# A change to a kernel

A Trainium2 kernel in raw Bass. Each change is traced through the code before it is run; then its result is given, and at the end why.

## The inputs

From the reference program:

~~~python
kernel_name = 'mk_adaln_ffn_d2_seqx_r4_bd82c9'
~~~

The reference program's inputs, by name, type and shape:

~~~text
x: float32 [64, 64, 1024]
cond_128: float32 [64, 128]
fside_S_0: float32 [64]
L0_cond_weight: float32 [64, 16, 9]
L0_cond_c_weight: float32 [64, 128]
L0_ffn_W_base: float32 [1024, 1024]
L0_ffn_b_base: float32 [1024]
L0_ffn_W_router: float32 [8, 1024]
L0_ffn_lora_A: float32 [8, 16, 1024]
L0_ffn_lora_B: float32 [8, 1024, 16]
L1_cond_W0: float32 [128, 128]
L1_cond_b0: float32 [128]
L1_cond_W1: float32 [128, 128]
L1_cond_b1: float32 [128]
L1_cond_W2: float32 [128, 8]
L1_cond_b2: float32 [8]
L1_cond_weight: float32 [8, 64, 64, 1]
L1_cond_bias_k: float32 [8, 64]
L1_ffn_W_base: float32 [1024, 1024]
L1_ffn_b_base: float32 [1024]
L1_ffn_W_gate: float32 [8, 1024]
L1_ffn_W_thr: float32 [1024]
L1_ffn_b_thr: float32 [1]
L1_ffn_A_w: float32 [8, 16, 1024]
L1_ffn_B_w: float32 [8, 1024, 16]
~~~

## The kernel

This version passes the check below. Parts that the changes do not touch are left out, as marked.

~~~python
from contextlib import ExitStack
import concourse.bass as bass
from concourse import mybir
F32 = mybir.dt.float32
F16 = mybir.dt.float16
ALU = mybir.AluOpType
ACT = mybir.ActivationFunctionType
AX = mybir.AxisListType
P = 128
NB, CH, L = 64, 64, 1024
D = CH * 2
TILES = NB // 2
KT = L // P
PH = 8
NGRP, CG, TAPS = 4, 16, 9
NNG = 2 * NGRP
BLK = L // PH + 1
BLKP = BLK + 1
EXP, RANK = 8, 16
ER = EXP * RANK
CD, HID, NK = 128, 128, 8
# ... lines 22 to 28 stand in the diff
S_HW = 2.0 / S_W
PSUM0 = 1.0 / (S_CONV * S_W)
PSUM1 = 1.0 / S_W
TINY = 1.1754944e-38
MAX_THR = 0.125
def wait(eng, sem, n):
    if isinstance(n, int) and n <= 0:
        return
    eng.wait_ge(sem, n)
class Step:
    def __init__(self, j, off, known=None):
        self.j, self.off, self.known = j, off, known
    def tile(self, d=0):
        return self.known[self.off + d] if self.known else self.j * 2 + self.off + d
    def pair(self, d=0):
        return self.j + (self.off + d) // 2
    def slot(self, d=0):
        return (self.off + d) % 2
    def there(self, d=0):
        return self.known is not None or 0 <= self.tile(d) < TILES
    def is_tile(self, n, d=0):
        return self.known is None and self.tile(d) == n
def pipeline(eng, body, loop_to, reach):
# ... lines 52 to 54 left out
    with eng.Fori(2, loop_to) as j:
        known = {n: j * 2 + n for n in range(reach[0], reach[1] + 1)}
        for count in known.values():
            eng.compute_val(count)
        for off in (0, 1):
            body(Step(j, off, known))
    for j in range(loop_to, TILES // 2 + 1):
        for off in (0, 1):
            body(Step(j, off))
def adaln_ffn(nc, x, emb_t, fside, conv_w, cw_t, w_l0, lora_b0, b_l0, mlp_w0, mlp_b0, mlp_w1,
              mlp_b1, mlp_w2, mlp_b2, kern_w, kern_b, w_l1, lora_b1, b_l1, b_thr, out):
    with ExitStack() as ctx:
        def sb(name, shape, dt=F32, stack=ctx):
            return stack.enter_context(nc.sbuf_tensor(name, shape, dt))
        def sem(name):
            return ctx.enter_context(nc.semaphore(name))
        w0 = sb("w0", [P, KT, 2, WROW], F16)
        bh = [sb(f"b{i}h", [P, L], F16) for i in range(2)]
        bl = [sb(f"b{i}l", [P, L], F16) for i in range(2)]
        toep_h = sb("toep_h", [P, 2 * PH, CH], F16)
        toep_l = sb("toep_l", [P, 2 * PH, CH], F16)
# ... lines 76 to 81 stand in the diff
        tie = sb("tie", [P, EXP, EXP])
# ... lines 83 to 89 stand in the diff
        yh = sb("yh", [P, KT, D], F16)
        yl = sb("yl", [P, KT, D], F16)
        zh = sb("zh", [P, KT, D], F16)
        zl = sb("zl", [P, KT, D], F16)
        x1 = sb("x1", [P, 2, L])
        x1h = sb("x1h", [P, L], F16)
# ... lines 96 to 102 stand in the diff
        dif = sb("dif", [P, EXP, EXP])
        gtm = sb("gtm", [P, EXP, EXP])
        rank = sb("rank", [P, EXP])
        wsel = sb("wsel", [P, EXP])
        wsum = sb("wsum", [P, 2])
        wden = sb("wden", [P, 1])
        winv = sb("winv", [P, 2])
        thr = sb("thr", [P, 1])
        hw = sb("hw", [P, ER])
        hwh = sb("hwh", [P, D], F16)
        hwl = sb("hwl", [P, D], F16)
        with ExitStack() as pre:
            kw = sb("kw", [NK, CH, CH], F32, pre)
            kb = sb("kb", [NK, CH], F32, pre)
            embt = sb("embt", [CD, NB], F32, pre)
# ... lines 118 to 124 stand in the diff
            mb0 = sb("mb0", [HID, 1], F32, pre)
            mb1 = sb("mb1", [HID, 1], F32, pre)
            mb2 = sb("mb2", [NB, NK], F32, pre)
            h1 = sb("h1", [HID, NB], F32, pre)
            h2 = sb("h2", [HID, NB], F32, pre)
            alg = sb("alg", [NB, NK], F32, pre)
            anm = sb("anm", [NB, 1], F32, pre)
            aex = sb("aex", [NB, NK], F32, pre)
            asum = sb("asum", [NB, 1], F32, pre)
            ainv = sb("ainv", [NB, 1], F32, pre)
            att = sb("att", [NB, NK], F32, pre)
            attt = sb("attt", [NK, NB], F32, pre)
        w1 = sb("w1", [P, KT, 2, WROW], F16)
        toep = x1[:, 0, :].rearrange("p (c o) -> p c o", o=CH)
        acc = [ctx.enter_context(nc.psum_tensor(f"acc{i}", [P, L], F32)) for i in range(2)]
        mix = ctx.enter_context(nc.psum_tensor("mix", [P, L], F32))
        gat = ctx.enter_context(nc.psum_tensor("gat", [P, HALF], F32))
        hwt = ctx.enter_context(nc.psum_tensor("hwt", [P, HALF], F32))
        s_zero = sem("s_zero")
        s_const = sem("s_const")
        s_toep = sem("s_toep")
# ... lines 146 to 154 left out
        s_bcast = sem("s_bcast")
        s_bcast_out = sem("s_bcast_out")
# ... lines 157 to 160 left out
        s_agg_out = sem("s_agg_out")
        s_stage = [sem(f"s_stage{i}") for i in range(STAGES)]
        s_split_h = sem("s_split_h")
        s_split_l = sem("s_split_l")
# ... lines 165 to 170 left out
        s_y32 = sem("s_y32")
# ... lines 172 to 179 left out
        s_hth = [sem("s_hth0"), sem("s_hth1")]
        s_htl = [sem("s_htl0"), sem("s_htl1")]
        s_acc = [sem("s_acc0"), sem("s_acc1")]
        s_x1 = sem("s_x1")
        s_x1h = sem("s_x1h")
        s_x1l = sem("s_x1l")
        s_x1b = sem("s_x1b")
        s_aggh = sem("s_aggh")
        s_aggl = sem("s_aggl")
        s_z = sem("s_z")
        s_z32 = sem("s_z32")
        s_zh = sem("s_zh")
        s_zl = sem("s_zl")
        s_o = sem("s_o")
        s_out = [sem(f"s_out{i}") for i in range(2)]
        def weights(src, dst, width):
            return [(src[:, k, :], dst[:, k, 0, 0:width], dst[:, k, 1, 0:width], width) for k in range(KT)]
        lora = [(b, bh[i][:, :], bl[i][:, :], L) for i, b in enumerate((lora_b0, lora_b1))]
        first, second = weights(w_l0, w0, L + G0W), weights(w_l1, w1, L + G1W)
# ... lines 199 to 209 stand in the diff
            return tab[:, bass.ds(n * D, D)] if not isinstance(n, int) else tab[:, n * D:(n + 1) * D]
        def agg_of(h, n):
            part = agg_t[h * CH:(h + 1) * CH, bass.ds(n, 1), :] if not isinstance(n, int) else \
                agg_t[h * CH:(h + 1) * CH, n:n + 1, :]
            return part.rearrange("p a o -> p (a o)")
        def rows(ap, n):
            return ap[bass.ds(n * D, D), :] if not isinstance(n, int) else ap[n * D:(n + 1) * D, :]
        block = ctx.enter_context(nc.Block())
        @block.sync
        def _(sp):
# ... lines 220 to 236 stand in the diff
                    wait(sp, s_o, s.tile(-1))
                if s.there(3) and not s.is_tile(1, 3):
                    wait(sp, s_xb, s.tile(2))
                if s.there(2):
                    wait(sp, s_xh, s.tile(3))
                    wait(sp, s_xl, s.tile(3))
                    wait(sp, s_conv, s.tile(1))
                    for g in range(NNG):
                        sp.dma_start(xp[:, s.slot(), g, :, :].rearrange("p h b -> p (h b)"),
                                     xs[g * CG:(g + 1) * CG, s.slot(), :, :, :]
                                     .rearrange("i f h b -> i f (h b)")).then_inc(s_xp[s.slot()], 16)
                if s.is_tile(-2):
                    for n in range(STAGES, LAYER0):
                        put_stage(n)
                if s.is_tile(-1):
                    for n in range(LAYER0, LAYER0 + 3):
                        put_stage(n)
                if s.is_tile(0):
                    for n in range(LAYER0 + 3, len(pieces)):
                        put_stage(n)
                if s.there(-2):
                    sp.dma_start(rows(out, s.tile(-2)), stage[:, s.slot(), 0:L]).then_inc(s_out[s.slot()], 16)
                if s.there(3) and not s.is_tile(1, 3):
                    load_x(s.slot(3), s.tile(3))
            pipeline(sp, body, TILES // 2 - 2, (-2, 4))
            for p in range(2):
                sp.wait_ge(s_out[p], 16 * TILES // 2)
        @block.gpsimd
        def _(pool):
            for dst, src in ((mw0[:, :], mlp_w0), (mb0[:, :], mlp_b0), (mw1[:, :], mlp_w1),
                             (mb1[:, :], mlp_b1), (mw2[:, :], mlp_w2),
                             (mb2[:, :], mlp_b2.partition_broadcast(NB))):
                pool.dma_start(dst, src).then_inc(s_mlp, 16)
            nc.gpsimd.memset(sel[:, :], 0.0).then_inc(s_const, 1)
            nc.gpsimd.memset(ident[:, :], 0.0).then_inc(s_const, 1)
            pool.wait_ge(s_const, 2)
            for h in range(2):
                nc.gpsimd.affine_select(out=sel[:, :], in_=sel[:, :], compare_op=ALU.not_equal, fill=1.0,
# ... lines 275 to 279 left out
            for dst, src in ((kb[:, :], kern_b), (kw[:, :, :], kern_w)):
                pool.dma_start(dst, src).then_inc(s_kern, 16)
            for dst, src in ((bthr, b_thr), (brow[0], b_l0), (brow[1], b_l1)):
                pool.dma_start(dst[:, :], src.partition_broadcast(P)).then_inc(s_rows, 16)
            nc.gpsimd.memset(tie[:, :, :], 0.0).then_inc(s_const, 1)
            nc.gpsimd.memset(aggh[:, :], 0.0).then_inc(s_const, 1)
            nc.gpsimd.memset(aggl[:, :], 0.0).then_inc(s_const, 1)
            pool.wait_ge(s_const, 6)
            nc.gpsimd.affine_select(out=tie[:, :, :], in_=tie[:, :, :], compare_op=ALU.is_ge, fill=-TINY,
                                    base=0, pattern=[[-1, EXP], [1, EXP]], channel_multiplier=0)\
                .then_inc(s_const, 1)
            def body(s):
                if s.there(0):
                    wait(pool, s_x1, s.tile(1))
                    wait(pool, s_x1h, s.tile(1))
                    wait(pool, s_x1l, s.tile(1))
                    if s.is_tile(0):
                        pool.wait_ge(s_rows, 16 * 3)
                    nc.gpsimd.tensor_tensor(x1[:, s.slot(), :], x1[:, s.slot(), :], brow[1][:, :], ALU.add)\
                        .then_inc(s_x1b, 1)
                if s.there(2):
                    wait(pool, s_x[s.slot()], (s.pair(2) + 1) * 16)
# ... lines 302 to 307 stand in the diff
        @block.scalar
        def _(act):
# ... lines 310 to 322 stand in the diff
                for q in range(2):
                    for e in range(2):
                        src = acc[1][q * CH:(q + 1) * CH, :].rearrange("p (o b) -> p b o", b=NB)
# ... lines 326 to 333 stand in the diff
                    wait(act, s_xp[s.slot()], (s.pair() + 1) * 16 * NNG)
                for n, (src, f0, f1, b0) in enumerate(by_phase(s.slot())):
                    a = nc.scalar.activation(xs[:, s.slot(), f0:f1, 0, b0:b0 + BLK - 1], src, ACT.Copy)
                a.then_inc(s_xh, 1)
            def prelude():
                act.wait_ge(s_mlp, 16 * 6)
                act.wait_ge(s_mlp_mm, 1)
                nc.scalar.activation(h1[:, :], hwt[:, 0:NB], ACT.Gelu, bias=mb0[:, 0:1]).then_inc(s_mlp_act, 1)
                act.wait_ge(s_toep, 16 * PH)
                nc.scalar.activation(toep_h[:, :, :], toep[:, :, :], ACT.Copy, scale=S_CONV).then_inc(s_toep_h, 1)
                act.wait_ge(s_mlp_mm, 2)
# ... lines 345 to 369 stand in the diff
                if s.there(0):
                    wait(act, s_ht[0], s.tile(1))
                    nc.scalar.activation(hwh[:, :], hwt[:, 0:D], ACT.Copy, scale=S_HW).then_inc(s_hth[0], 1)
                if s.there(1):
# ... lines 374 to 390 stand in the diff
                        act.wait_ge(s_const, 8)
                    else:
                        wait(act, s_z, s.tile(0))
                    for h in range(2):
                        a = nc.scalar.activation(aggh[h * CH:(h + 1) * CH, h * CH:(h + 1) * CH],
                                                 agg_of(h, s.tile()), ACT.Copy, scale=S_AGG)
                    a.then_inc(s_aggh, 1)
# ... lines 398 to 405 stand in the diff
                                         accum_out=wsum[:, 0:1]).then_inc(s_ex[1], 1)
                    nc.scalar.activation(wsum[:, 1:2], lg[:, EXP:EXP + 1], ACT.Exp, scale=-1.0,
                                         bias=nthr[:, 0:1]).then_inc(s_ex[1], 1)
                    wait(act, s_ht[1], s.tile(0))
                    nc.scalar.activation(hwh[:, :], hwt[:, 0:D], ACT.Copy, scale=S_HW).then_inc(s_hth[1], 1)
            pipeline(act, body, TILES // 2 - 1, (-1, 4))
        @block.vector
        def _(dve):
            def low(dst, full, high, scale, done):
# ... lines 415 to 423 stand in the diff
                if n == 0:
                    dve.wait_ge(s_cond, 16 * 3)
                    nc.vector.tensor_tensor(row32[:, n, :], gat[0:NB, 128:128 + CH], fsb[:, :], ALU.add)\
                        .then_inc(s_row, 1)
                else:
                    nc.vector.tensor_copy(row32[:, n, :], gat[0:NB, 128:128 + CH]).then_inc(s_row, 1)
                dve.wait_ge(s_row, 3 * n + 1)
                nc.vector.tensor_scalar(row16[0:NB, n, :], row32[:, n, :], scale, None, ALU.mult)\
                    .then_inc(s_row, 1)
# ... lines 433 to 439 stand in the diff
                nc.vector.tensor_tensor(alg[:, :], hwt[0:NB, 256:256 + NK], mb2[:, :], ALU.add)\
                    .then_inc(s_mlp_dve, 1)
# ... lines 442 to 456 stand in the diff
                wait(dve, s_xh, s.tile(3))
                for src, f0, f1, b0 in by_phase(s.slot()):
                    a = nc.vector.tensor_tensor(xs[:, s.slot(), f0:f1, 1, b0:b0 + BLK - 1], src,
                                                xs[:, s.slot(), f0:f1, 0, b0:b0 + BLK - 1], ALU.subtract)
                a.then_inc(s_xl, 1)
            DEPTH0, DEPTH1 = 6, 9
            def gate0(s):
                t0 = s.tile() * (DEPTH0 + DEPTH1) - DEPTH1
                if s.is_tile(0):
                    t0 = 0
                wait(dve, s_g[0], s.tile(1))
                nc.vector.tensor_scalar(lg[:, 0:EXP], gat[:, ER:ER + EXP], PSUM0, None, ALU.mult)\
                    .then_inc(s_dve, 1)
                dve.wait_ge(s_dve, t0 + 1)
                nc.vector.tensor_reduce(nmax[:, :], lg[:, 0:EXP], AX.X, ALU.max, negate=True)\
                    .then_inc(s_lg[0], 1)
                wait(dve, s_ex[0], s.tile(1))
                nc.vector.tensor_tensor(dif[:, :, :], ex[:, :].unsqueeze(1).broadcast_to([P, EXP, EXP]),
                                        ex[:, :].unsqueeze(2).broadcast_to([P, EXP, EXP]), ALU.subtract)\
                    .then_inc(s_dve, 1)
                if s.is_tile(0):
# ... lines 478 to 490 left out
            def weigh(i):
                nc.vector.scalar_tensor_tensor(
                    out=hw[:, :].rearrange("p (e r) -> p e r", e=EXP),
                    in0=gat[:, 0:ER].rearrange("p (e r) -> p e r", e=EXP), scalar=winv[:, 0:1],
                    in1=wsel[:, :].unsqueeze(2).broadcast_to([P, EXP, RANK]),
                    op0=ALU.mult, op1=ALU.mult).then_inc(s_hw[i], 1)
            def gate1(s):
                t0 = s.tile() * (DEPTH0 + DEPTH1) + DEPTH0 - DEPTH1
                if not s.there(0):
# ... lines 500 to 505 left out
                    .then_inc(s_lg[1], 1)
                wait(dve, s_ex[1], s.tile(0) * 2)
                nc.vector.tensor_scalar(wsum[:, 1:2], wsum[:, 1:2], 1.0, None, ALU.add).then_inc(s_dve, 1)
                dve.wait_ge(s_dve, t0 + 2)
                nc.vector.reciprocal(winv[:, :], wsum[:, :]).then_inc(s_dve, 1)
                dve.wait_ge(s_dve, t0 + 3)
                nc.vector.tensor_scalar(thr[:, :], winv[:, 1:2], MAX_THR, None, ALU.mult).then_inc(s_dve, 1)
                dve.wait_ge(s_dve, t0 + 4)
                nc.vector.tensor_scalar(rank[:, :], ex[:, :], winv[:, 0:1], thr[:, 0:1], ALU.mult,
                                        ALU.subtract).then_inc(s_dve, 1)
                dve.wait_ge(s_dve, t0 + 5)
                nc.vector.tensor_scalar(wsel[:, :], rank[:, :], 0.0, None, ALU.max).then_inc(s_dve, 1)
                dve.wait_ge(s_dve, t0 + 6)
                nc.vector.tensor_reduce(wden[:, :], wsel[:, :], AX.X, ALU.add).then_inc(s_dve, 1)
                dve.wait_ge(s_dve, t0 + 7)
                nc.vector.scalar_tensor_tensor(out=thr[:, :], in0=wden[:, :], scalar=0.0, in1=wden[:, :],
                                               op0=ALU.is_equal, op1=ALU.add).then_inc(s_dve, 1)
                dve.wait_ge(s_dve, t0 + 8)
                nc.vector.reciprocal(winv[:, 0:1], thr[:, :]).then_inc(s_dve, 1)
# ... lines 525 to 531 stand in the diff
                    nc.vector.scalar_tensor_tensor(
                        out=act32[:, :, :], in0=mix[:, :].rearrange("p (j n) -> p j n", n=D),
# ... lines 534 to 539 stand in the diff
                    if s.is_tile(2) or s.is_tile(3):
                        dve.wait_ge(s_split_l, 2 * LAYER0)
                    if s.there(-4):
                        wait(dve, s_out[s.slot()], s.pair(-2) * 16)
                    nc.vector.scalar_tensor_tensor(out=stage[:, s.slot(), 0:L], in0=acc[1][:, :], scalar=PSUM1,
                                                   in1=x1[:, s.slot(), :], op0=ALU.mult, op1=ALU.add)\
# ... lines 546 to 551 stand in the diff
                        .then_inc(s_zl, 1)
                if s.there(2) and not s.is_tile(1, 2):
                    split_x(s)
                if s.is_tile(-2):
                    prelude()
                if s.there(0):
                    wait(dve, s_hth[0], s.tile(1))
                    low(hwl[:, :], hwt[:, 0:D], hwh[:, :], S_HW, s_htl[0])
                if s.there(1):
                    wait(dve, s_conv, s.tile(2))
                    wait(dve, s_zl, s.tile(0))
                    nc.vector.tensor_tensor(
                        y_out, conv_out,
                        row_of(ctxb, s.tile(1)).rearrange("p (g o) -> p g o", g=NNG).unsqueeze(2)
                        .broadcast_to([P, NNG, PH, CG]), ALU.add).then_inc(s_y32, 1)
                    wait(dve, s_yh, s.tile(2))
# ... lines 568 to 574 stand in the diff
                if s.there(0):
                    wait(dve, s_acc[0], s.tile(1))
                    wait(dve, s_xb, s.tile(1))
                    wait(dve, s_o, s.tile(-1))
                    if s.is_tile(0):
                        dve.wait_ge(s_toep_l, 1)
                    nc.vector.scalar_tensor_tensor(out=x1[:, s.slot(), :], in0=acc[0][:, :], scalar=PSUM0,
                                                   in1=xb[:, s.slot(), :], op0=ALU.mult, op1=ALU.add)\
                        .then_inc(s_x1, 1)
                    wait(dve, s_aggh, s.tile(1))
                    for h in range(2):
                        a = nc.vector.scalar_tensor_tensor(
                            out=aggl[h * CH:(h + 1) * CH, h * CH:(h + 1) * CH], in0=agg_of(h, s.tile()),
                            scalar=S_AGG, in1=aggh[h * CH:(h + 1) * CH, h * CH:(h + 1) * CH],
                            op0=ALU.mult, op1=ALU.subtract)
                    a.then_inc(s_aggl, 1)
                    wait(dve, s_x1h, s.tile(1))
                    nc.vector.tensor_tensor(x1l[:, :], x1[:, s.slot(), :], x1h[:, :], ALU.subtract)\
                        .then_inc(s_x1l, 1)
                if s.is_tile(0):
                    for n in range(LAYER0 + 3, 2 * LAYER0):
                        split_low(n)
                if s.there(-1):
# ... lines 598 to 606 stand in the diff
            def gates(i, ah, al, width, k):
                for n, (a, w) in enumerate(((ah, 0), (ah, 1), (al, 0))):
                    m = nc.tensor.matmul(gat[:, 0:width], a[:, k, :], (w0, w1)[i][:, k, w, :][:, L:L + width],
                                         start=(k == 0 and n == 0), stop=(k == KT - 1 and n == 2))
                return m
            def base(i, ah, al, k):
                for n, (a, w) in enumerate(((ah, 0), (ah, 1), (al, 0))):
                    for h in range(2):
                        nc.tensor.matmul(acc[i][:, h * HALF:(h + 1) * HALF], a[:, k, :],
                                         (w0, w1)[i][:, k, w, :][:, h * HALF:(h + 1) * HALF],
                                         start=(k == 0 and n == 0), stop=False)
            def lora_b(i):
                for n, (a, w) in enumerate(((hwh, bh[i]), (hwh, bl[i]), (hwl, bh[i]))):
                    for h in range(2):
                        m = nc.tensor.matmul(acc[i][:, h * HALF:(h + 1) * HALF], a[:, :],
                                             w[:, h * HALF:(h + 1) * HALF], start=False, stop=(n == 2))
                m.then_inc(s_acc[i], 1)
            def turn_hw(i):
                nc.tensor.transpose(hwt[:, 0:D], hw[:, :], ident[:, :]).then_inc(s_ht[i], 1)
            def conv(s):
                for g in range(NNG):
                    c0 = (g % NGRP) * CG
                    for n, (part, band) in enumerate(((0, toep_h), (0, toep_l), (1, toep_h))):
                        for b in range(2):
                            m = nc.tensor.matmul(mix[:, g * P:(g + 1) * P],
                                                 xp[:, s.slot(1), g, part, b:b + P],
                                                 band[:, PH * b:PH * (b + 1), c0:c0 + CG],
                                                 start=(n == 0 and b == 0), stop=(n == 2 and b == 1))
                m.then_inc(s_conv, 1)
            def mixing():
                for j in range(KT):
                    for n, (a, w) in enumerate(((x1h, aggh), (x1h, aggl), (x1l, aggh))):
                        m = nc.tensor.matmul(mix[:, j * D:(j + 1) * D], a[:, j * P:(j + 1) * P], w[:, :],
# ... lines 640 to 655 stand in the diff
                    .then_inc(s_row_mm, 1)
                pe.wait_ge(s_mlp, 16 * 6)
                nc.tensor.matmul(hwt[:, 0:NB], mw0[:, :], embt[:, :], start=True, stop=True).then_inc(s_mlp_mm, 1)
                pe.wait_ge(s_row, 3)
                pe.wait_ge(s_const, 5)
# ... lines 661 to 667 stand in the diff
            def attention():
                pe.wait_ge(s_mlp_dve, 4)
                nc.tensor.transpose(gat[0:NK, 256:256 + NB], att[:, :], ident[0:NB, 0:NB]).then_inc(s_mlp_mm, 1)
                pe.wait_ge(s_mlp_dve, 5)
                pe.wait_ge(s_kern, 16 * 2)
                nc.tensor.matmul(gat[0:NB, 128:128 + CH], attt[:, :], kb[:, :], start=True, stop=True)\
                    .then_inc(s_row_mm, 1)
# ... lines 675 to 681 stand in the diff
                    c = 32 * r + 2 * o
                    m = nc.tensor.matmul(acc[1][:, o * NB:(o + 1) * NB],
                                         kw[:, c:c + 2, :].rearrange("k a i -> k (a i)"), attt[:, :],
                                         start=True, stop=True)
                m.then_inc(s_agg, 1)
# ... lines 687 to 712 stand in the diff
                    turn_hw(0)
                if s.there(1):
                    if s.is_tile(0, 1):
                        pe.wait_ge(s_toep_l, 1)
# ... lines 717 to 726 stand in the diff
                    lora_b(0)
                if s.there(-1):
                    wait(pe, s_zh, s.tile(0))
                    wait(pe, s_zl, s.tile(0))
                    if s.is_tile(0, -1):
                        pe.wait_ge(s_split_l, 2 * LAYER0)
                    wait(pe, s_o, s.tile(-1))
                    for k in range(KT):
                        m = gates(1, zh, zl, G1W, k)
                    m.then_inc(s_g[1], 1)
                    for k in range(KT):
# ... lines 738 to 750 stand in the diff
                    lora_b(1)
            pipeline(pe, body, TILES // 2 - 1, (-1, 3))
def kernel(**inputs):
    import numpy as _np
    import concourse.bacc as _bacc
    from concourse import mybir as _mybir
    from concourse.bass_utils import run_bass_kernel_spmd as _run
    a = {k: _np.asarray(v) for k, v in inputs.items()}
    w0 = _np.concatenate([a["L0_ffn_W_base"], a["L0_ffn_lora_A"].reshape(ER, L), a["L0_ffn_W_router"]])
    w1 = _np.concatenate([a["L1_ffn_W_base"], a["L1_ffn_A_w"].reshape(ER, L), a["L1_ffn_W_gate"],
                          a["L1_ffn_W_thr"].reshape(1, L)])
    args = [
# ... lines 763 to 769 stand in the diff
        ("b_l0", a["L0_ffn_b_base"]),
        ("mlp_w0", a["L1_cond_W0"]),
        ("mlp_b0", a["L1_cond_b0"].reshape(HID, 1)),
        ("mlp_w1", a["L1_cond_W1"]),
        ("mlp_b1", a["L1_cond_b1"].reshape(HID, 1)),
        ("mlp_w2", a["L1_cond_W2"]),
        ("mlp_b2", a["L1_cond_b2"]),
        ("kern_w", a["L1_cond_weight"].reshape(NK, CH, CH)),
        ("kern_b", a["L1_cond_bias_k"]),
        ("w_l1", w1.reshape(L + G1W, KT, P).transpose(2, 1, 0)),
        ("lora_b1", a["L1_ffn_B_w"].transpose(0, 2, 1).reshape(ER, L)),
        ("b_l1", a["L1_ffn_b_base"]),
        ("b_thr", a["L1_ffn_b_thr"]),
    ]
    nc = _bacc.Bacc("TRN2", target_bir_lowering=False, num_devices=1)
    arrays, aps = {}, {}
    for name, v in args:
        v = _np.ascontiguousarray(v)
        arrays[f"{name}_dram"] = v
        aps[name] = nc.dram_tensor(f"{name}_dram", v.shape, _mybir.dt.from_np(v.dtype), kind="ExternalInput").ap()
    aps["out"] = nc.dram_tensor("out_dram", (NB * CH, L), _mybir.dt.float32, kind="ExternalOutput").ap()
    adaln_ffn(nc, **aps)
    r = _run(nc, [arrays], core_ids=[0])
    return r.results[0]["out_dram"].reshape(NB, CH, L)
~~~

## The check

Each version is built for the chip and then run in the instruction-level simulator with its race detector on. The run must end, and the outputs must be finite and agree with the reference within bounds. A version can fail by a data race, a semaphore race, a deadlock, NaN or inf, wrong values, a read of memory that it has not written, or a refusal by the build. The simulator fills memory that was never written with NaN and refuses most reads of bytes that still belong to an earlier tile. The race detector takes semaphore waits and drains, with what follows from them, as order. Queue order serves between TensorE's matmuls and transposes, except in the row-tile case below; on another engine it does not order a compute instruction's write after an earlier compute instruction's read, whatever the distance. It also counts as data races, when nothing orders them, two engines on one PSUM bank and 32-partition quadrant, reads included; two matmuls from different row tiles of one tiling mode into one bank and quadrant; and two Pool instructions in which different Q7 cores both read or both write the same 16 partitions, the cores being counted from each operand's start partition. A wait on an engine's compute instruction covers its earlier compute instructions. Most reads of SBUF or PSUM bytes last written under another tensor's name are refused, padding included.

## Change 1, to the kernel above

~~~diff
--- before.py
+++ after.py
@@ -22,7 +22,7 @@
 HALF = L // 2
 G0W, G1W = ER + EXP, ER + EXP + 1
 WROW = 1168
-STAGES = 3
+STAGES = 4
 S_CONV = 4.0
 S_W = 1024.0
 S_AGG = 64.0
@@ -76,6 +76,7 @@
         ctxb = sb("ctxb", [P, NB * CH])
         aggb = sb("aggb", [P, NB * CH])
         agg_t = sb("agg_t", [P, TILES, CH])
+        row16 = sb("row16", [P, 2, CH], F16)
         brow = [sb(f"brow{i}", [P, L]) for i in range(2)]
         ident = sb("ident", [P, P])
         sel = sb("sel", [P, NB], F16)
@@ -83,7 +84,8 @@
         bthr = sb("bthr", [P, 1])
         nthr = sb("nthr", [P, 1])
         x_in = sb("x_in", [P, 2, L])
-        xb = sb("xb", [P, 2, L])
+        xb_all = sb("xb_all", [P, 2 * L])
+        xb = xb_all[:, :].rearrange("p (s l) -> p s l", s=2)
         xs = sb("xs", [P, 2, PH, 2, BLKP], F16)
         xp = sb("xp", [P, 2, NNG, 2, BLKP], F16)
         act32 = sb("act32", [P, KT, D])
@@ -96,7 +98,7 @@
         x1l = sb("x1l", [P, L], F16)
         aggh = sb("aggh", [P, D], F16)
         aggl = sb("aggl", [P, D], F16)
-        stage = sb("stage", [P, STAGES, WROW])
+        stage = sb("stage", [P, STAGES - 1, WROW])
         lg = sb("lg", [P, EXP + 1])
         nmax = sb("nmax", [P, 1])
         ex = sb("ex", [P, EXP])
@@ -118,7 +120,6 @@
             cwt = sb("cwt", [CD, CH], F32, pre)
             fsb = sb("fsb", [NB, CH], F32, pre)
             row32 = sb("row32", [NB, 2, CH], F32, pre)
-            row16 = sb("row16", [P, 2, CH], F16, pre)
             mw0 = sb("mw0", [CD, HID], F32, pre)
             mw1 = sb("mw1", [HID, HID], F32, pre)
             mw2 = sb("mw2", [HID, NK], F32, pre)
@@ -199,11 +200,16 @@
         pieces = first + lora[:1] + second[5:] + lora[1:] + second[:5]
         LAYER0 = KT + 1
         CLEAR = LAYER0 + 4
+        slots = [n % STAGES if n < LAYER0 else n % (STAGES - 1) for n in range(len(pieces))]
+        LAST_IN_XB = max(n for n in range(len(pieces)) if slots[n] == STAGES - 1)
+        def staged(n):
+            width = pieces[n][3]
+            return stage[:, slots[n], 0:width] if slots[n] < STAGES - 1 else xb_all[:, 0:width]
+        def landed(eng, n):
+            eng.wait_ge(s_stage[slots[n]], 16 * slots[0:n + 1].count(slots[n]))
         def by_phase(slot):
             v = x_in[:, slot, :].rearrange("p (b f) -> p f b", f=PH)
             return ((v[:, PH // 2:PH, :], 0, PH // 2, 1), (v[:, 0:PH // 2, :], PH // 2, PH, 0))
-        def bcast_acc(n):
-            return acc[n % 2 if n < 4 else 1]
         conv_out = mix[:, :].rearrange("p (g c o) -> p g c o", g=NNG, c=PH)
         y_out = act32[:, :, :].rearrange("p c (g o) -> p g c o", g=NNG)
         def row_of(tab, n):
@@ -220,17 +226,19 @@
             def load_x(slot, n):
                 sp.dma_start(x_in[:, slot, :], rows(x, n)).then_inc(s_x[slot], 16)
             def put_stage(n):
-                sp.wait_ge(s_split_h, n - STAGES + 1)
-                sp.wait_ge(s_split_l, n - STAGES + 1)
-                src, _, _, width = pieces[n]
-                sp.dma_start(stage[:, n % STAGES, 0:width], src).then_inc(s_stage[n % STAGES], 16)
-            load_x(0, 0)
+                before = [m for m in range(n) if slots[m] == slots[n]]
+                if before:
+                    sp.wait_ge(s_split_h, before[-1] + 1)
+                    sp.wait_ge(s_split_l, before[-1] + 1)
+                sp.dma_start(staged(n), pieces[n][0]).then_inc(s_stage[slots[n]], 16)
             for dst, src in ((embt, emb_t), (cwt, cw_t)):
                 sp.dma_start(dst[:, :], src).then_inc(s_cond, 16)
             sp.dma_start(fsb[:, :], fside.partition_broadcast(NB)).then_inc(s_cond, 16)
-            sp.wait_ge(s_zero, 1)
+            load_x(0, 0)
             for f in range(PH):
-                sp.dma_start(toep[f:P:PH, PH - 1 - f:PH - 1 - f + TAPS, :], conv_w).then_inc(s_toep, 16)
+                sp.dma_start(toep[f:P:PH, :, :], conv_w[:, f:f + 2 * PH, :]).then_inc(s_toep, 16)
+            for n in range(STAGES):
+                put_stage(n)
             load_x(1, 1)
             def body(s):
                 if s.there(-2):
@@ -302,6 +310,8 @@
                     wait(pool, s_x1, s.tile(1))
                     if s.is_tile(0, 2):
                         pool.wait_ge(s_rows, 16 * 3)
+                        pool.wait_ge(s_split_h, LAST_IN_XB + 1)
+                        pool.wait_ge(s_split_l, LAST_IN_XB + 1)
                     nc.gpsimd.tensor_tensor(xb[:, s.slot(), :], x_in[:, s.slot(), :], brow[0][:, :], ALU.add)\
                         .then_inc(s_xb, 1)
             pipeline(pool, body, TILES // 2 - 1, (1, 4))
@@ -310,13 +320,12 @@
             def split_high(n):
                 if n == CLEAR:
                     act.wait_ge(s_agg, 2)
-                _, dst, _, width = pieces[n]
-                act.wait_ge(s_stage[n % STAGES], 16 * (n // STAGES + 1))
-                nc.scalar.activation(dst, stage[:, n % STAGES, 0:width], ACT.Copy, scale=S_W).then_inc(s_split_h, 1)
+                landed(act, n)
+                nc.scalar.activation(pieces[n][1], staged(n), ACT.Copy, scale=S_W).then_inc(s_split_h, 1)
             def rows_out(n):
                 act.wait_ge(s_bcast, n + 1)
-                k = n % 4
-                nc.scalar.activation((ctxb, aggb)[n // 4][:, k * L:(k + 1) * L], bcast_acc(n)[:, :], ACT.Copy)\
+                k = n // 2
+                nc.scalar.activation((ctxb, aggb)[n % 2][:, k * L:(k + 1) * L], acc[1][:, :], ACT.Copy)\
                     .then_inc(s_bcast_out, 1)
             def agg_out(r):
                 act.wait_ge(s_agg, r + 1)
@@ -326,8 +335,6 @@
                         a = nc.scalar.activation(agg_t[e * CH:(e + 1) * CH, :, 32 * r + q:32 * r + 32:2],
                                                  src[:, e:NB:2, :], ACT.Copy)
                 a.then_inc(s_agg_out, 1)
-            for n in range(STAGES):
-                act.dma_start(stage[:, n, 0:pieces[n][3]], pieces[n][0]).then_inc(s_stage[n], 16)
             def split_x(s):
                 wait(act, s_x[s.slot()], (s.pair(2) + 1) * 16)
                 if s.there(0):
@@ -345,25 +352,27 @@
                 nc.scalar.activation(h2[:, :], gat[:, 0:NB], ACT.Gelu, bias=mb1[:, 0:1]).then_inc(s_mlp_act, 1)
                 rows_out(0)
                 split_high(0)
+                split_high(1)
                 act.wait_ge(s_mlp_dve, 2)
                 nc.scalar.activation(aex[:, :], alg[:, :], ACT.Exp, bias=anm[:, 0:1], accum_out=asum[:, 0:1])\
                     .then_inc(s_mlp_act, 1)
-                rows_out(1)
-                split_high(1)
-                rows_out(2)
-                split_high(2)
-                rows_out(3)
+                for n in range(2, 5):
+                    split_high(n)
             def body(s):
-                if s.there(-1):
+                def z_high():
                     wait(act, s_z32, s.tile(0))
                     nc.scalar.activation(zh[:, :, :], act32[:, :, :], ACT.Copy).then_inc(s_zh, 1)
+                if s.there(-1) and not s.is_tile(1):
+                    z_high()
                 if s.there(0):
                     wait(act, s_lg[0], s.tile(1))
                     nc.scalar.activation(ex[:, :], lg[:, 0:EXP], ACT.Exp, bias=nmax[:, 0:1])\
                         .then_inc(s_ex[0], 1)
+                if s.is_tile(1):
+                    z_high()
                 if s.there(2) and not s.is_tile(1, 2):
                     if s.is_tile(0, 2):
-                        act.wait_ge(s_zero, 3)
+                        act.wait_ge(s_zero, 2)
                     split_x(s)
                 if s.is_tile(-2):
                     prelude()
@@ -374,17 +383,16 @@
                     wait(act, s_y32, s.tile(2))
                     nc.scalar.activation(yh[:, :, :], act32[:, :, :], ACT.Copy).then_inc(s_yh, 1)
                 if s.is_tile(-1):
-                    for n in range(3, LAYER0):
+                    for n in range(5, LAYER0):
                         split_high(n)
                         if n == 5:
                             split_x(s)
-                        if n >= 5:
-                            rows_out(n - 1)
+                        if n == 6:
+                            rows_out(1)
                     agg_out(0)
+                    agg_out(1)
                     for n in range(LAYER0, LAYER0 + 3):
                         split_high(n)
-                        if n == LAYER0:
-                            agg_out(1)
                 if s.there(0):
                     if s.is_tile(0):
                         act.wait_ge(s_agg_out, 2)
@@ -398,8 +406,12 @@
                     wait(act, s_x1, s.tile(1))
                     nc.scalar.activation(x1h[:, :], x1[:, s.slot(), :], ACT.Copy).then_inc(s_x1h, 1)
                 if s.is_tile(0):
+                    rows_out(2)
+                    rows_out(3)
                     for n in range(LAYER0 + 3, 2 * LAYER0):
                         split_high(n)
+                    for n in range(4, 8):
+                        rows_out(n)
                 if s.there(-1):
                     wait(act, s_lg[1], s.tile(0))
                     nc.scalar.activation(ex[:, :], lg[:, 0:EXP], ACT.Exp, bias=nmax[:, 0:1],
@@ -415,9 +427,8 @@
                 return nc.vector.scalar_tensor_tensor(out=dst, in0=full, scalar=scale, in1=high,
                                                       op0=ALU.mult, op1=ALU.subtract).then_inc(done, 1)
             def split_low(n):
-                _, high, dst, width = pieces[n]
                 dve.wait_ge(s_split_h, n + 1)
-                low(dst, stage[:, n % STAGES, 0:width], high, S_W, s_split_l)
+                low(pieces[n][2], staged(n), pieces[n][1], S_W, s_split_l)
             def split_rows(n):
                 dve.wait_ge(s_row_mm, n + 1)
                 scale = (S_CONV, 1.0)[n]
@@ -433,7 +444,6 @@
                 dve.wait_ge(s_row, 3 * n + 2)
                 low(row16[NB:P, n, :], row32[:, n, :], row16[0:NB, n, :], scale, s_row)
             def prelude():
-                split_rows(0)
                 dve.wait_ge(s_toep_h, 1)
                 low(toep_l[:, :, :], toep[:, :, :], toep_h[:, :, :], S_CONV, s_toep_l)
                 dve.wait_ge(s_mlp_mm, 3)
@@ -442,15 +452,17 @@
                 dve.wait_ge(s_mlp_dve, 1)
                 nc.vector.tensor_reduce(anm[:, :], alg[:, :], AX.X, ALU.max, negate=True).then_inc(s_mlp_dve, 1)
                 split_low(0)
+                split_low(1)
                 dve.wait_ge(s_mlp_act, 3)
                 nc.vector.reciprocal(ainv[:, :], asum[:, :]).then_inc(s_mlp_dve, 1)
                 dve.wait_ge(s_mlp_dve, 3)
                 nc.vector.tensor_scalar(att[:, :], aex[:, :], ainv[:, 0:1], None, ALU.mult).then_inc(s_mlp_dve, 1)
-                split_low(1)
+                split_low(2)
                 dve.wait_ge(s_mlp_mm, 4)
                 nc.vector.tensor_copy(attt[:, :], gat[0:NK, 256:256 + NB]).then_inc(s_mlp_dve, 1)
                 split_rows(1)
-                split_low(2)
+                split_low(3)
+                split_low(4)
                 dve.wait_ge(s_rows, 16 * 3)
                 nc.vector.tensor_scalar(nthr[:, :], bthr[:, :], -1.0, None, ALU.mult).then_inc(s_nthr, 1)
             def split_x(s):
@@ -525,7 +537,7 @@
                 dve.wait_ge(s_dve, t0 + 9)
                 weigh(1)
             def body(s):
-                if s.there(-1):
+                def z_add():
                     wait(dve, s_z, s.tile(0))
                     if s.there(0):
                         wait(dve, s_yl, s.tile(1))
@@ -534,6 +546,8 @@
                         scalar=1.0 / S_AGG,
                         in1=row_of(aggb, s.tile(-1)).unsqueeze(1).broadcast_to([P, KT, D]),
                         op0=ALU.mult, op1=ALU.add).then_inc(s_z32, 1)
+                if s.there(-1) and not s.is_tile(1):
+                    z_add()
                 if s.there(-2):
                     wait(dve, s_acc[1], s.tile(-1))
                     wait(dve, s_x1b, s.tile(-1))
@@ -546,6 +560,8 @@
                         .then_inc(s_o, 1)
                 if s.there(0):
                     gate0(s)
+                if s.is_tile(1):
+                    z_add()
                 if s.there(-1):
                     wait(dve, s_zh, s.tile(0))
                     nc.vector.tensor_tensor(zl[:, :, :], act32[:, :, :], zh[:, :, :], ALU.subtract)\
@@ -568,7 +584,7 @@
                     nc.vector.tensor_tensor(yl[:, :, :], act32[:, :, :], yh[:, :, :], ALU.subtract)\
                         .then_inc(s_yl, 1)
                 if s.is_tile(-1):
-                    for n in range(3, LAYER0 + 3):
+                    for n in range(5, LAYER0 + 3):
                         split_low(n)
                         if n == 5:
                             split_x(s)
@@ -598,9 +614,9 @@
                     gate1(s)
                     wait(dve, s_hth[1], s.tile(0))
                     low(hwl[:, :], hwt[:, 0:D], hwh[:, :], S_HW, s_htl[1])
-            nc.vector.memset(toep[:, :, :], 0.0).then_inc(s_zero, 1)
-            for slot in range(2):
-                nc.vector.memset(xs[:, slot, :, :, :], 0.0).then_inc(s_zero, 1)
+            for b0, b1 in ((0, 1), (BLK - 1, BLKP)):
+                nc.vector.memset(xs[:, :, :, :, b0:b1], 0.0).then_inc(s_zero, 1)
+            split_rows(0)
             pipeline(dve, body, TILES // 2 - 1, (-1, 4))
         @block.tensor
         def _(pe):
@@ -640,16 +656,23 @@
                                              start=(n == 0), stop=(n == 2))
                 m.then_inc(s_z, 1)
             def spread(n):
-                if n >= 4:
+                if n >= 1:
                     pe.wait_ge(s_bcast_out, n)
-                elif n >= 2:
-                    pe.wait_ge(s_bcast_out, n - 1)
+                if n == 2:
+                    pe.wait_ge(s_agg_out, 2)
                 for b in range(16):
-                    k = 16 * (n % 4) + b
-                    m = nc.tensor.matmul(bcast_acc(n)[:, b * CH:(b + 1) * CH],
-                                         sel[:, k:k + 1].broadcast_to([P, P]), row16[:, n // 4, :],
+                    k = 16 * (n // 2) + b
+                    m = nc.tensor.matmul(acc[1][:, b * CH:(b + 1) * CH],
+                                         sel[:, k:k + 1].broadcast_to([P, P]), row16[:, n % 2, :],
                                          start=True, stop=True)
                 m.then_inc(s_bcast, 1)
+            def mix_channels(s, d=0):
+                wait(pe, s_x1h, s.tile(1 + d))
+                wait(pe, s_x1l, s.tile(1 + d))
+                wait(pe, s_aggl, s.tile(1 + d))
+                if s.there(1):
+                    wait(pe, s_y32, s.tile(2 + d))
+                mixing()
             def prelude():
                 pe.wait_ge(s_cond, 16 * 3)
                 nc.tensor.matmul(gat[0:NB, 128:128 + CH], embt[:, :], cwt[:, :], start=True, stop=True)\
@@ -661,7 +684,6 @@
                 pe.wait_ge(s_mlp_act, 1)
                 nc.tensor.matmul(gat[:, 0:NB], mw1[:, :], h1[:, :], start=True, stop=True).then_inc(s_mlp_mm, 1)
                 spread(0)
-                spread(1)
                 pe.wait_ge(s_mlp_act, 2)
                 nc.tensor.matmul(hwt[0:NB, 256:256 + NK], h2[:, :], mw2[:, :], start=True, stop=True)\
                     .then_inc(s_mlp_mm, 1)
@@ -675,7 +697,7 @@
                 pe.wait_ge(s_row, 6)
             def aggregate(r):
                 if r == 0:
-                    pe.wait_ge(s_bcast_out, 8)
+                    pe.wait_ge(s_bcast_out, 2)
                 else:
                     pe.wait_ge(s_agg_out, r)
                 for o in range(16):
@@ -687,26 +709,30 @@
             def body(s):
                 if s.is_tile(-1):
                     prelude()
+                    attention()
                 if s.there(0):
                     wait(pe, s_yh, s.tile(1))
                     wait(pe, s_yl, s.tile(1))
                     if s.is_tile(0):
-                        pe.wait_ge(s_bcast_out, 4)
                         for k in range(KT):
                             pe.wait_ge(s_split_h, k + 1)
                             pe.wait_ge(s_split_l, k + 1)
                             m = gates(0, yh, yl, G0W, k)
                             base(0, yh, yl, k)
-                            if 2 <= k < 6:
-                                spread(k + 2)
-                            elif k >= 6:
-                                aggregate(k - 6)
+                            if k == 3:
+                                spread(1)
+                            if k in (5, 7):
+                                aggregate((k - 5) // 2)
                         m.then_inc(s_g[0], 1)
                         pe.wait_ge(s_split_l, LAYER0)
                     else:
                         for k in range(KT):
                             m = gates(0, yh, yl, G0W, k)
                         m.then_inc(s_g[0], 1)
+                        if s.is_tile(1):
+                            mix_channels(s, -1)
+                            for n in range(4, 8):
+                                spread(n)
                         for k in range(KT):
                             base(0, yh, yl, k)
                     wait(pe, s_hw[0], s.tile(1))
@@ -717,10 +743,6 @@
                     wait(pe, s_xp[s.slot(1)], (s.pair(1) + 1) * 16 * NNG)
                     wait(pe, s_z32, s.tile(0))
                     conv(s)
-                if s.is_tile(-1):
-                    spread(2)
-                    spread(3)
-                    attention()
                 if s.there(0):
                     wait(pe, s_hth[0], s.tile(1))
                     wait(pe, s_htl[0], s.tile(1))
@@ -738,13 +760,11 @@
                         base(1, zh, zl, k)
                     wait(pe, s_hw[1], s.tile(0))
                     turn_hw(1)
-                if s.there(0):
-                    wait(pe, s_x1h, s.tile(1))
-                    wait(pe, s_x1l, s.tile(1))
-                    wait(pe, s_aggl, s.tile(1))
-                    if s.there(1):
-                        wait(pe, s_y32, s.tile(2))
-                    mixing()
+                if s.is_tile(0):
+                    spread(2)
+                    spread(3)
+                elif s.there(0):
+                    mix_channels(s)
                 if s.there(-1):
                     wait(pe, s_hth[1], s.tile(0))
                     wait(pe, s_htl[1], s.tile(0))
@@ -763,7 +783,7 @@
         ("x", a["x"].reshape(NB * CH, L)),
         ("emb_t", a["cond_128"].T),
         ("fside", a["fside_S_0"]),
-        ("conv_w", a["L0_cond_weight"].transpose(1, 2, 0)),
+        ("conv_w", _np.pad(a["L0_cond_weight"].transpose(1, 2, 0), ((0, 0), (PH - 1, PH - 1), (0, 0)))),
         ("cw_t", a["L0_cond_c_weight"].T),
         ("w_l0", w0.reshape(L + G0W, P, PH)[:, :, ::-1].transpose(1, 2, 0)),
         ("lora_b0", a["L0_ffn_lora_B"].transpose(0, 2, 1).reshape(ER, L)),
~~~

### Trace

1. Hunks in order.
- `STAGES` becomes 4: four `s_stage` semaphores. `row16` moves out of the `pre` stack. `xb` becomes a view of `xb_all` [P, 2048]. `stage` keeps 3 slots.
- New `slots`, `LAST_IN_XB`, `staged`, `landed`. `bcast_acc` goes.
- Sync: `put_stage` waits on the slot's last user, the Toeplitz load reads a padded `conv_w`, the `s_zero` wait goes, and the first four pieces are issued here.
- Pool: the first `xb` write waits for both splits.
- Scalar: `rows_out` reads only `acc[1]` and alternates `ctxb`/`aggb`. Splits and `z_high` are reordered.
- Vector: only `xs` edges are cleared, `split_rows(0)` comes first, and `z_add` is deferred at tile 1.
- Tensor: spreads, aggregates, `attention` and the first mixing move.
- Host: `conv_w` is padded.

2. Space. `row16` adds 256 bytes to the main part; `w1` (37376) exceeds `pre` (about 19.9 KB), so `pre` does not set the peak. Sum: w0 37376, bh/bl 8192, toep_h/l 4096, ctxb/aggb 32768, agg_t 8192, row16 256, brow 8192, ident/sel/tie 896, bthr/nthr 8, x_in/xb 16384, xs/xp 16640, act32 4096, y/z parts 8192, x1 8192, x1h/x1l 4096, aggh/aggl 512, stage 14016, small ones and hw about 1450, w1 37376. That is about 210.9 thousand bytes. The Trainium skill's SBUF page gives about 208 KiB usable. It fits with about 2 KB left; padding a dozen tiny tensors costs some 200 bytes.

3. Toeplitz. `conv_w` is now [16, 9+14=23, 64]; `f:f+2*PH` ends at 23 for f=7. Entry c holds tap f+c-7, so tap t sits at c=7-f+t, the old position `PH - 1 - f`. The pads supply the zeros. Partitions `f:P:PH` for eight f cover all 128, and 16*64=1024 fills `x1[:, 0, :]`. No memset remains to order, so the missing `s_zero` wait loses nothing.

4. `xs` edges. BLK=129, BLKP=130. Phases 0..3 write columns 1..128, phases 4..7 write 0..127. Left over: 0 and 129 for the first, 128 and 129 for the second. The memsets cover 0:1 and 128:130. Column 128 of phases 0..3 is overwritten by ScalarE after `act.wait_ge(s_zero, 2)`; VectorE's low write follows `s_xh`. The view has at most four free dims (2,8,2,2), which the 4-D layout holds.

5. Slots. There are 8+1+3+1+5=18 pieces. Slots: 0,1,2,3,0,1,2,3,0, then 0,1,2,0,1,2,0,1,2. `LAST_IN_XB`=7, width 1160 of 2048. Piece 8 waits for split 5; piece 9 shares slot 0 and waits for split 9, with `landed` count 4, so 64. One DMA per semaphore is in flight at a time, since each reuse waits for the split that saw the last one land. Piece 17 waits for split 15. No mixed increments.

6. Can Pool overwrite staged data in `xb`? It waits `s_split_h` and `s_split_l` at 8 before its first write, and its slot 1 write comes later still. Does that close a cycle? Sync at tile -1 waits `s_xb` 1, but pieces 4..8 were already issued at tile -2. ScalarE reaches split 8 through `rows_out(1)`, which needs `spread(1)` at PE k=3 of tile 0. That needs splits 1..4 and y of tile 0; conv of tile 0 needs only the xp DMA of sync's tile -2. No cycle.

7. Preludes. PE waits `s_row` 3; `split_rows(0)` runs before the pipeline and needs only `s_cond` and the first matmul. ScalarE: h1, toep_h, h2, `rows_out(0)`, splits 0 and 1, aex, splits 2..4. VectorE: split_low 0 and 1, ainv, att, split_low 2, attt, `split_rows(1)`, 3, 4. Each low follows its high. Piece 4 needs split 1 plus `s_xh` and `s_xl` 1, both from `split_x`, ahead of each prelude. `attention` ahead of conv waits for nothing that conv supplies.

8. Tile 0 on PE. k=3: `spread(1)` waits `s_bcast_out` 1. k=5: `aggregate(0)` waits 2, given by `rows_out(1)` after split 6; splits up to 6 were needed already. k=7: `aggregate(1)` waits `s_agg_out` 1, which follows split 8, itself free of PE past k=5. Then `agg_out(1)`, pieces 9..11. Those write w1 from byte 23360, beyond `pre`. Piece 13 waits `s_agg` 2, so kw is finished. `row16`, read until `spread(7)`, is now outside that region.

9. acc[1] reuse. `spread(2)` waits agg_out 2 and bcast_out 2; each later spread waits for its predecessor's evacuation. Is `base(1)` at tile 1 held behind `rows_out(7)`, with no such wait printed? It waits `s_zh` 1, and `z_high` follows `rows_out(7)` on ScalarE, so the wait covers it. Base(0) now lives alone in acc[0], in other banks.

10. Broadcast order: n=0..7 gives rows 16*(n//2)+b and destination half n%2, k=n//2, in step with `rows_out`. VectorE's first read of ctxb follows `s_split_h` 1, issued after `rows_out(0)`. aggb block 0 follows `s_split_h` 8; blocks for tile 8 onward come long before.

11. Tile 1. ScalarE, still in its tile 0 body, waits in `rows_out(4)` for `s_bcast` 5. PE must pass gates for y of tile 1 (yh, yl at 2, done in tile 0 bodies) and `mix_channels(s, -1)`: x1h 1, x1l 1, aggl 1, y32 2, all tile 0 products placed before that block or independent of it. Spreads 4..7 then alternate with `rows_out`. No cycle. Pieces 12..17 come from sync's tile 0 body, whose waits ahead of `put_stage` (xb 2, xh 3, xl 3, conv 1) are earlier work.

12. The removed end-of-tile-0 mixing also guarded acc[0]: does base(0) of tile 1 overwrite it while x1 is being computed? `mix_channels(s, -1)` waits x1h 1 and x1l 1 before base, and those follow `s_x1`. Gates before it touch only gat, released by `s_hw[0]` 1. Closed.

13. Deferred z. VectorE's gate0 waits `s_g[0]` 2 and `s_ex[0]` 2; ScalarE now does ex before `z_high`, so neither blocks. `z_add` waits `s_z` 1 and `s_yl` 2, so act32 is free. Conv of tile 2 waits `s_z32` 1 before rewriting mix. New x1h of tile 1 waits `s_z` 1; x1l follows x1h. The second mixing at tile 1 waits x1h 2 and y32 3, as the steady loop does. `is_tile` is false in the loop, so the steady trips are unchanged.

14. Weighing. Nothing found stays open. Riskiest is PE reusing acc[0] and acc[1] at tile 1 without direct waits; the x1h and x1l waits inside `mix_channels(s, -1)` and the `s_zh` wait before `base(1)` close them. Next is staging in `xb_all`, closed by `pool.wait_ge(s_split_l, LAST_IN_XB + 1)`. Left-out pipeline lines 52 to 54 are taken as the static lead-in. The forecast is a pass.

Verdict before the run: it passes the check (chance of passing: 86 in 100).

### Result

The version passed the check.

## Why change 1 passed

A near version failed with a data race:

~~~text
RaceCondition: Single-core race (core 0)
WRITE(w1) without proper synchronization with prior op READ(row16) which is PE instruction #341, but this WRITE is only synchronized with PE instructions through #277.
Prior Instruction I-1851 :  PE Matmult out=[dt.float32@acc1_set+960:[[1024, 128], [1, 64]]] in=[dt.float16@row16_set:[[128, 128], [1, 64]], dt.float16@sel_set+47:[[64, 128], [0, 128]]] start_tensor_calc=True stop_tensor_calc=True tile_size=(128, 128) tile_position=(0, 0)  update:S[s_bcast]++1
[cut]
~~~

From that version to this one:

~~~diff
--- before.py
+++ after.py
@@ -77,4 +77,5 @@
         aggb = sb("aggb", [P, NB * CH])
         agg_t = sb("agg_t", [P, TILES, CH])
+        row16 = sb("row16", [P, 2, CH], F16)
         brow = [sb(f"brow{i}", [P, L]) for i in range(2)]
         ident = sb("ident", [P, P])
@@ -120,5 +121,4 @@
             fsb = sb("fsb", [NB, CH], F32, pre)
             row32 = sb("row32", [NB, 2, CH], F32, pre)
-            row16 = sb("row16", [P, 2, CH], F16, pre)
             mw0 = sb("mw0", [CD, HID], F32, pre)
             mw1 = sb("mw1", [HID, HID], F32, pre)
~~~

The easiest place to break is the memory of `row16`. `w1` is allocated after the `pre` stack is released, so it reuses those bytes. This change moves the last spreads to tile 1, `for n in range(4, 8): spread(n)`, while `split_high` and `split_low` already fill `w1` in tile 0. The line that keeps it right is `row16 = sb("row16", [P, 2, CH], F16)` among the permanent tensors.

In the near version the tensor was in `pre`. Its message names a PE read with `sel_set+47`, `row16_set` at offset 0 and output `acc1_set+960`. Since 47 = 16·2+15, 960 = 15·64 and n is even, this is the last matmul of `spread(4)`.

Counted from the allocations without padding, `row16` lay at bytes 17920 to 18175 of `pre`. The low half of `w1` for k=3 spans 16352 to 18687, so the writer is likely `split_low(16)`. The message does not give its id. The last PE work these splits have seen is `spread(3)`, through `rows_out(3)`; `act.wait_ge(s_agg, 2)` reaches only the second aggregate, and `rows_out(4)` comes after the splits. This fits the message: from #277 to #341 are 64 instructions, 24 for the gates of tile 1, 24 for the mixing and 16 for `spread(4)`.

The rule comes from the message: a write needs synchronisation with an earlier read of the same bytes on another engine. The skill says that engines are ordered only through semaphores.

On a chip. No chip run of this version is shown, and a pass in the simulator leaves that open.

The trace in hindsight. The forecast was right. Step 8 decided it: `row16` is "now outside that region", though step 14 ranks other risks higher.

Step 2, "small ones and hw about 1450": they sum to 1696, so the total is 211176 bytes and about 1,650 are left, before padding.

Step 6, "conv of tile 0 needs only the xp DMA": it also waits `pe.wait_ge(s_toep_l, 1)`, which VectorE's prelude gives.

Step 8, "splits up to 6 were needed already": `rows_out(1)` follows `split_high(6)`, the seventh; k=5 waits for six. Nothing in piece 6 waits on that PE point, so no cycle.

The result settles the space and deadlock doubts. Step 14 rested on the left-out pipeline lines.

To carry over. When reads of a setup tensor move later in a kernel whose later buffer reuses the setup memory, compare the last such read with the first overlapping write and the semaphore values the writer has seen, or check that the tensor has left the reused region.
